# Filler matmuls on TensorE at four idle points of a five-layer GNN kernel

A Trainium2 kernel in raw Bass, reviewed for correctness before it was run.

## The reference

~~~python
import numpy as np
import jax
import jax.numpy as jnp
def _softmax(x, axis=-1):
    return jax.nn.softmax(x, axis=axis)
def _gelu(x):
    return jax.nn.gelu(x, approximate=True)
def _silu(x):
    return jax.nn.silu(x)
def _sigmoid(x):
    return jax.nn.sigmoid(x)
def _layernorm(x, axis=-1, eps=1e-05):
    m = jnp.mean(x, axis=axis, keepdims=True)
    v = jnp.var(x, axis=axis, keepdims=True)
    return (x - m) / jnp.sqrt(v + eps)
def _scatter_add(tgt, idx, src, axis=0):
    return tgt.at[idx].add(src)
def _segment_sum(src, seg, n):
    return jax.ops.segment_sum(src, seg, n)
kernel_name = 'mk_gnn_preln_d1_gnn_r32_9c816e'
def setup_inputs(seed: int=0):
    np.random.seed(seed)
    _w = jnp.asarray
    def _rec_inputs():
        import jax
        import jax.numpy as jnp
        _gk = jax.random.key(seed)
        x = -0.0003713 + 1 * jax.random.normal(jax.random.fold_in(_gk, 1), (3125, 128), jnp.float32)
        _s = jax.random.randint(jax.random.fold_in(_gk, 2), (50000,), 0, 3125, jnp.int32)
        _d = jax.random.randint(jax.random.fold_in(_gk, 3), (50000,), 0, 3125, jnp.int32)
        _loop = jnp.arange(3125, dtype=jnp.int32)
        src = jnp.concatenate([_s, _d, _loop])
        dst = jnp.concatenate([_d, _s, _loop])
        _o = jnp.argsort(dst, stable=True)
        src = src[_o]
        dst = dst[_o]
        edge_attr_16 = jax.random.uniform(jax.random.fold_in(_gk, 11), (103125, 16), jnp.float32, 0.0, 1)
        return (x, src, dst, edge_attr_16)
    x, src, dst, edge_attr_16 = _rec_inputs()
    def _L0_gnn_setup():
        import jax, jax.numpy as jnp
        import numpy as np
        N_NODES = 3125
        N_EDGES = 50000
        EMB = 128
        EDGE_F = 16
        BN_EPS = 1e-05
        def _gin_conv(x, src, dst, edge_attr, w1, b1, bn_w, bn_b, w2, b2, ew, eb):
            edge_emb = edge_attr @ ew.T + eb
            n = x.shape[0]
            agg_x = jax.ops.segment_sum(x[src], dst, num_segments=n) + x
            agg_e = jax.ops.segment_sum(edge_emb, dst, num_segments=n) + eb
            h = jnp.concatenate([agg_x, agg_e], axis=1)
            h = h @ w1.T + b1
            mean = jnp.mean(h, axis=0)
            var = jnp.mean((h - mean) ** 2, axis=0)
            h = (h - mean) * jax.lax.rsqrt(var + BN_EPS) * bn_w + bn_b
            h = jax.nn.relu(h)
            return h @ w2.T + b2
        key = jax.random.key(seed)
        ks = jax.random.split(key, 12)
        s = 0.05
        x = jax.random.normal(ks[0], (N_NODES, EMB), jnp.float32)
        edge_attr = jax.random.uniform(ks[1], (N_EDGES, EDGE_F), jnp.float32)
        edge_index = jax.random.randint(ks[2], (2, N_EDGES), 0, N_NODES, jnp.int32)
        W1 = jax.random.normal(ks[3], (5, 2 * EMB, 2 * EMB), jnp.float32) * s
        B1 = jax.random.normal(ks[4], (5, 2 * EMB), jnp.float32) * s
        BNW = jax.random.uniform(ks[5], (5, 2 * EMB), jnp.float32, 0.5, 1.5)
        BNB = jax.random.normal(ks[6], (5, 2 * EMB), jnp.float32) * s
        W2 = jax.random.normal(ks[7], (5, EMB, 2 * EMB), jnp.float32) * s
        B2 = jax.random.normal(ks[8], (5, EMB), jnp.float32) * s
        EW = jax.random.normal(ks[9], (5, EMB, EDGE_F), jnp.float32) * s
        EB = jax.random.normal(ks[10], (5, EMB), jnp.float32) * s
        return {'x': x, 'edge_attr': edge_attr, 'W1': W1, 'B1': B1, 'BNW': BNW, 'BNB': BNB, 'W2': W2, 'B2': B2, 'EW': EW, 'EB': EB, 'edge_index': edge_index}
    _L0_gnn_all = _L0_gnn_setup()
    _L0_gnn_in = {k: v for k, v in _L0_gnn_all.items() if k in ('W1', 'B1', 'BNW', 'BNB', 'W2', 'B2', 'EW', 'EB')}
    del _L0_gnn_all
    return {'x': x, 'src': src, 'dst': dst, 'edge_attr_16': edge_attr_16, 'L0_gnn_W1': _L0_gnn_in['W1'], 'L0_gnn_B1': _L0_gnn_in['B1'], 'L0_gnn_BNW': _L0_gnn_in['BNW'], 'L0_gnn_BNB': _L0_gnn_in['BNB'], 'L0_gnn_W2': _L0_gnn_in['W2'], 'L0_gnn_B2': _L0_gnn_in['B2'], 'L0_gnn_EW': _L0_gnn_in['EW'], 'L0_gnn_EB': _L0_gnn_in['EB']}
def reference(x, src, dst, edge_attr_16, L0_gnn_W1, L0_gnn_B1, L0_gnn_BNW, L0_gnn_BNB, L0_gnn_W2, L0_gnn_B2, L0_gnn_EW, L0_gnn_EB):
    import jax
    import jax.numpy as jnp
    def _L0_gnn_ref(x, edge_attr, W1, B1, BNW, BNB, W2, B2, EW, EB, edge_index):
        import jax, jax.numpy as jnp
        import numpy as np
        N_NODES = 3125
        N_EDGES = 50000
        EMB = 128
        EDGE_F = 16
        BN_EPS = 1e-05
        def _gin_conv(x, src, dst, edge_attr, w1, b1, bn_w, bn_b, w2, b2, ew, eb):
            edge_emb = edge_attr @ ew.T + eb
            n = x.shape[0]
            agg_x = jax.ops.segment_sum(x[src], dst, num_segments=n) + x
            agg_e = jax.ops.segment_sum(edge_emb, dst, num_segments=n) + eb
            h = jnp.concatenate([agg_x, agg_e], axis=1)
            h = h @ w1.T + b1
            mean = jnp.mean(h, axis=0)
            var = jnp.mean((h - mean) ** 2, axis=0)
            h = (h - mean) * jax.lax.rsqrt(var + BN_EPS) * bn_w + bn_b
            h = jax.nn.relu(h)
            return h @ w2.T + b2
        src, dst = (edge_index[0], edge_index[1])
        h = x
        for l in range(5):
            h = _gin_conv(h, src, dst, edge_attr, W1[l], B1[l], BNW[l], BNB[l], W2[l], B2[l], EW[l], EB[l])
            if l < 4:
                h = jax.nn.relu(h)
        return h
    edge_index = jnp.stack([src, dst])
    h = jnp.maximum(_layernorm(x, axis=-1), 0.0)
    x = x + _L0_gnn_ref(h, edge_attr_16, L0_gnn_W1, L0_gnn_B1, L0_gnn_BNW, L0_gnn_BNB, L0_gnn_W2, L0_gnn_B2, L0_gnn_EW, L0_gnn_EB, edge_index)
    return x
_drawn_inputs = setup_inputs
def setup_inputs(seed=0):
    import zlib
    import numpy as np
    out = dict(_drawn_inputs(seed))
    spreads = {}
    factors = {}
    for name, (base, spread) in spreads.items():
        noise = np.random.default_rng([zlib.crc32(name.encode()), seed]).standard_normal(out[name].shape)
        drawn = base * np.exp(spread * noise) if base else spread * noise
        out[name] = jnp.asarray(drawn.astype(out[name].dtype))
    for name, factor in factors.items():
        out[name] = (out[name] * factor).astype(out[name].dtype)
    return out
~~~

## The kernel before

This version passed the check below.

Parts that the change does not touch are left out, as marked.

~~~python
import concourse.bass as bass
from concourse import mybir
from contextlib import ExitStack
P = 128
N_NODES, D = 3125, 128
N_EDGES, EDGE_F = 103125, 16
HID = 2 * D
LAYERS = 5
EPS = 1e-5
NODE_TILES = -(-N_NODES // P)
LAST_ROWS = N_NODES - (NODE_TILES - 1) * P
REC = 1 + EDGE_F
GW = 3
SG = 6
SC = SG * GW
COLS = 25 * 7 * SC
STRIPS = COLS // SC
GROUPS = COLS // GW
CHUNKS = 7
CW = COLS // CHUNKS
CSTRIPS = CW // SC
WIN_G = P
WIN = 2 * P
STEP = 8
AW = NODE_TILES * GW
AP = AW + 1
SLOTS = 2
DST_SLOTS = 2
CNT_BANKS = 3
FIRSTS = -(-N_EDGES // WIN) - 1
LIN = (FIRSTS + 1) * WIN
PAIRS = LIN + WIN
FAR = 1 << 20
STRIPS0, GB = 10, 126
BLOCK0 = STRIPS0 * SG
BLOCKS = 1 + -(-(GROUPS - BLOCK0) // GB)
KEYG = BLOCK0 + (BLOCKS - 1) * GB
CHUNK_GROUPS = GROUPS // CHUNKS
OV = 2
KEYS = KEYG + OV * CHUNKS
ROW_TILES = 33
RUN = 11
TILES = ROW_TILES * NODE_TILES
STEPS = -(-(-(-N_EDGES // P)) // RUN)
DW = 40
LEAD = 6
ATTR_PARTS = ((0, 2), (2, 4), (4, 9), (9, 16), (16, 25))
DST_ROWS = (13, 12)
ORDER = -(-N_EDGES // P)
SELF_TILE = TILES
BATCH = 5
PAD_TILES = TILES + NODE_TILES
BATCHES = PAD_TILES // BATCH
UNITS = -(-NODE_TILES // 4)
UW = 4 * P
TERMS = 6
SK = TERMS * REC
PIECES = 2
UPPER = 64
LW = 504
WIDTHS = [min(LW, N_NODES - c * LW) for c in range(CHUNKS)]
LN_SCALE = 1024.0
TOP = 2.0 ** 14
ALU = mybir.AluOpType
ACT = mybir.ActivationFunctionType
F32, BF16, FP16, I32 = mybir.dt.float32, mybir.dt.bfloat16, mybir.dt.float16, mybir.dt.int32
AX = mybir.AxisListType
W1A, W2T, B1, BNW, BNB, B2 = 0, 256, 512, 514, 516, 518
WP_COLS = 646
W1B, EWB = 0, 256
MP_COLS = 256 + SK
PLUS1, S_A, S_B, M_A, M_B, EPSC, ZERO, STACK = 0, 1, 2, 3, 4, 5, 6, 8
C_COLS = STACK + SK
ds = bass.ds
STAGE, DST_AT, TAB_AT, X_AT, ATTR_AT = 616, 1640, 1706, 1772, 2028
SUMS_AT, SQUARES_AT, SHIFT_AT, NORM_AT = 7, 20, 34, 36
PICK_AT, OV_KEYS_AT, CHECK_AT = 32, 45, 74
PAIR = 2
OV_AT = (56, 60, 74, 98, 124, 148, 170)
SPARE_ROWS, LO_AT = 6, 2250
AGG0_AT, AGG0_SPAN = 68, 106
class Steps:
    def __init__(self, engine, sem, base=0):
        self.engine, self.sem, self.base, self.n = engine, sem, base, 0
    def then(self, ins):
        self.n += 1
        ins.then_inc(self.sem, 1)
        self.engine.wait_ge(self.sem, self.base + self.n)
def in_block(b):
# ... lines 90 to 113 left out
def last_step(c):
    return max(i for i in range(STEPS) if window_of(i, 0) < (c + 1) * CW)
def step_strip(i):
    return max(i - LEAD, 0)
def ln_tiles(u, at):
    return range(2 * (u - at), min(2 * (u - at) + 2, NODE_TILES)) if at <= u else ()
def diag_pieces():
    pieces = []
    for k in range(NODE_TILES):
        a, end = k * P, min((k + 1) * P, COLS)
        while a < end:
            b = min(end, (a // CW + 1) * CW)
            pieces.append((k, a, b))
            a = b
# ... lines 128 to 131 left out
def gin_program(nc, x, first, dst_lin, pair_lin, order, dst_win, src, dst, attr, consts, wpack, mpack, out, rest_dram, starts, picks):
    assert COLS % CHUNKS == 0 and CW % SC == 0 and CHUNKS % 2 == 1 and UNITS % 2 == 1
    assert SG * AW <= 512 and PAD_TILES % BATCH == 0 and TILES * P >= N_EDGES and STEPS * RUN <= TILES
    with ExitStack() as whole:
        def sem(name):
            return whole.enter_context(nc.semaphore(name))
        def sb(ctx, name, shape, dt):
            return ctx.enter_context(nc.sbuf_tensor(name, shape, dt))
        banks = [whole.enter_context(nc.psum_tensor(f"bank{i}", [P, 512], F32)) for i in range(8)]
        adj_t = sb(whole, "adj", [P, NODE_TILES * COLS], BF16)
        adj = adj_t[:, :].rearrange("p (k c) -> p k c", k=NODE_TILES)
        hp_t = sb(whole, "h_pieces", [P, NODE_TILES * PIECES * D], FP16)
        hp = hp_t[:, :].rearrange("p (k s f) -> p k s f", k=NODE_TILES, s=PIECES)
        h1 = sb(whole, "h1", [P, 2, COLS], F32)
        agg0 = h1[:, 1, :]
# ... lines 147 to 153 left out
        def half_of(s):
            return hp[UPPER * s:UPPER * s + LAST_ROWS, NODE_TILES - 1, 0, :]
        def pieces_of(k):
            return range(PIECES if k < NODE_TILES - 1 else 1)
        def units(view, u):
            return view[:, 4 * u:min(4 * u + 4, NODE_TILES)]
        def rest_view(c, w):
            return h1[:, 0, :].bitcast(BF16)[:, ds(c * (2 * LW), w)]
        l_c = sem("consts_loaded")
        l_wp = sem("weights_loaded")
# ... lines 164 to 168 left out
        def edge_weight_product(pe, bank):
            return nc.tensor.matmul(bank[0:SK, 0:HID], mp[:, EWB:EWB + SK], mp[:, W1B:W1B + HID], start=True, stop=True,
                                    skip_group_check=True)
        def edge_weight_pieces(V, steps, mt, bank):
# ... lines 173 to 178 left out
        with ExitStack() as ctx:
# ... lines 180 to 183 left out
            iota_a = sb(ctx, "iota_a", [P, AP], BF16)
            iota_lo = sb(ctx, "iota_lo", [P, P], BF16)
            diag_a = sb(ctx, "diag_a", [SK, SK], BF16)
            diag_b = sb(ctx, "diag_b", [SK, SK], BF16)
# ... lines 188 to 212 left out
            key_lo = carve(KEYS * 2).rearrange("p (g t) -> p g t", t=2)
            sums = agg0[0:REC, 0:CW]
            at = CW
            dst_oh = agg0[:, at:at + DST_SLOTS * RUN * DW].rearrange("p (b x) -> p b x", b=DST_SLOTS)
            at += DST_SLOTS * RUN * DW
            piece = agg0[0:SK, at:at + CW // 2].bitcast(BF16)
            at += CW // 2
            iota_d = agg0[:, at:at + DW]
            assert at + DW <= 4 * CW and LO_AT >= 5 * CW
            at = LO_AT + PAIR * SG * P // 2
            ov_st = agg0[:, at:at + OV * AW // 2].bitcast(BF16)
# ... lines 224 to 232 left out
            ov_pair, ov_hi, ov_rel = spare(3, 0, 2 * n_ov, words), spare(4, 0, n_ov, words), spare(4, n_ov, n_ov)
            ov_lo = adj[0:CHUNKS, SPARE_ROWS - 1, ATTR_AT:ATTR_AT + n_ov]
            ov_a = adj[0:CHUNKS, SPARE_ROWS - 1, ATTR_AT + n_ov:ATTR_AT + 2 * n_ov]
            assert OV == 2 and 3 * n_gr <= ROW_TILES * REC and 2 * n_ov <= ROW_TILES * REC
            s0 = STAGE // 2
# ... lines 238 to 245 left out
            def lo_st(b):
                return adj[0:in_block(b), 2 * b + 1, STAGE + 4 * WIN_G:STAGE + 5 * WIN_G]
            def a_st(b):
                return adj[0:in_block(b), 2 * b + 1, STAGE + 5 * WIN_G:STAGE + 6 * WIN_G]
            def less_st(b):
                return wordsf[0:in_block(b), 2 * b + 1, s0:s0 + FIRSTS]
# ... lines 252 to 257 left out
            def squares(k):
                return adj[:, 21 + k // 8, STAGE + k % 8 * D:STAGE + (k % 8 + 1) * D]
            rel_d = wordsf[:, :, DST_AT // 2:DST_AT // 2 + ROW_TILES]
            tab = wordsf[:, :, TAB_AT // 2:TAB_AT // 2 + ROW_TILES]
# ... lines 262 to 322 left out
            PIECES_OWN = diag_pieces()
# ... lines 324 to 347 left out
            with nc.Block() as block:
                @block.sync
                def _(sp):
# ... lines 351 to 393 left out
                    for c in range(CHUNKS):
# ... lines 395 to 398 left out
                        sp.dma_start(adj[UPPER:UPPER + LAST_ROWS, NODE_TILES - 1, c * CW:(c + 1) * CW],
                                     adj[0:LAST_ROWS, NODE_TILES - 1, c * CW:(c + 1) * CW]).then_inc(s_copy, 16)
                    sp.wait_ge(s_copy, 16 * CHUNKS)
                @block.gpsimd
                def _(pool):
# ... lines 404 to 417 left out
                    nc.gpsimd.iota(iota_d, [[1, DW]], base=0, channel_multiplier=0,
                                   allow_small_or_imprecise_dtypes=True).then_inc(s_iota, 1)
                    pool.wait_ge(s_ident0, 1)
                    nc.gpsimd.affine_select(out=ident[:, :], in_=ident[:, :], compare_op=ALU.not_equal, fill=1.0,
# ... lines 422 to 491 left out
                def _(dve):
                    V = nc.vector
# ... lines 494 to 551 left out
                    def one_hots(n, g, tiles):
                        if n >= SLOTS:
                            dve.wait_ge(s_cnt, last_counted(n - SLOTS) + 1)
                        equal(lo_oh[n % SLOTS][:, 0:tiles * P], iota_lo, key_lo[:, g:g + tiles], P, tiles)
                        equal(a_oh[n % SLOTS][:, 0:tiles * AP], iota_a, key_a[:, g:g + tiles], AP, tiles).then_inc(s_oh, 1)
                    dve.wait_ge(s_first, 16)
# ... lines 558 to 570 left out
                    steps.then(last)
                    dve.wait_ge(s_iota, 1)
                    dst_one_hots(0)
                    dst_one_hots(1)
# ... lines 575 to 642 left out
                    edge_weight_pieces(V, steps, mt0, stack_ps)
                @block.tensor
                def _(pe):
                    def transpose_keys(bank, at, st, n):
                        return nc.tensor.matmul(bank[:, at:at + n], st, ident[0:n, 0:n], start=(at == 0), stop=True,
                                                skip_group_check=True)
                    def transposes(b):
                        pe.wait_ge(s_key, 2 * b + 2)
                        if b >= 2:
                            pe.wait_ge(s_kout, 2 * b - 2)
                        bank = agg0_ps[b % 2]
                        if b < BLOCKS:
                            transpose_keys(bank, 0, lo_st(b), in_block(b))
# ... lines 656 to 661 left out
                    def counts(n, batch, first, tiles):
# ... lines 663 to 667 left out
                        for g in range(tiles):
                            last = nc.tensor.matmul(cnt_ps[n % CNT_BANKS][:, g * AW:(g + 1) * AW], lo[:, g * P:(g + 1) * P],
                                                    a[:, g * AP:g * AP + AW], start=(g == 0), stop=True,
                                                    skip_group_check=True)
                        last.then_inc(s_cnt, 1)
                    def attr_step(i):
                        pe.wait_ge(s_doh, i + 1)
                        k = i // 3
                        for m, (a, _) in enumerate(ATTR_PARTS):
                            if i == 3 * a:
                                pe.wait_ge(s_attr[m], 16)
                        for q in range(RUN):
                            t = (i % 3) * RUN + q
                            c0 = window_of(i, q)
                            for c in range(CHUNKS):
                                a, b = max(c0, c * CW), min(c0 + DW, (c + 1) * CW)
                                if a >= b:
                                    continue
                                opens = c not in begun
                                if opens:
                                    begun.add(c)
                                    if c >= 2:
                                        pe.wait_ge(s_sums, c - 1)
                                last = nc.tensor.matmul(att_ps[c % 2][0:REC, a - c * CW:b - c * CW],
                                                        attr_i[:, k, t * REC:(t + 1) * REC],
                                                        dst_oh[:, i % DST_SLOTS, q * DW + a - c0:q * DW + b - c0],
                                                        start=opens, stop=True, skip_group_check=True)
                        last.then_inc(s_step, 1)
                        for c in range(CHUNKS):
                            if i == last_step(c):
                                pe.sem_inc(s_att, 1)
                    begun = set()
                    for i in range(LEAD):
                        attr_step(i)
                    transposes(0)
                    for u in range(STRIPS):
                        for c in range(CHUNKS):
                            if u == OV_AT[c]:
                                counts(overflow_at(c), overflow_batch(c), 0, OV)
                        for b in range(1, BLOCKS):
                            if u == keys_strip(b) + 1:
                                transposes(b)
                        if u == OV_KEYS_AT + 1:
                            transposes(BLOCKS)
                        counts(strip_at(u), batch_at(u), u % PAIR * SG, SG)
                        if u + LEAD < STEPS:
                            attr_step(u + LEAD)
                        for c in range(CHUNKS):
                            if u == step_strip(last_step(c)) + 2:
                                pe.wait_ge(s_sums, c + 1)
                                if c >= 1:
                                    pe.wait_ge(s_s6, c)
                                stack(CW).then_inc(s_stk, 1)
                            if u == step_strip(last_step(c)) + 4:
                                pe.wait_ge(s_diag_m, 1)
                                pe.wait_ge(s_pc, 2 * c + 1)
                                take_off(diag_a, CW).then_inc(s_stk, 1)
                            if u == step_strip(last_step(c)) + 6:
                                pe.wait_ge(s_pc, 2 * c + 2)
                                take_off(diag_b, CW).then_inc(s_stk, 1)
                        if u == CHECK_AT + 6:
                            pe.wait_ge(s_bad, 1)
                            pe.wait_ge(s_s6, CHUNKS)
                            nc.tensor.matmul(stack_ps[0:1, 0:1], bad[:, 4:5], ones[:, :], start=True, stop=True,
                                             skip_group_check=True).then_inc(s_all, 1)
                        for c, k in agg0_steps(u):
                            if k == 0:
                                pe.wait_ge(s_own, own_before(c))
                                pe.wait_ge(s_ov, OV * (c + 1))
                                pe.wait_ge(hp_done, UNITS)
                                if c >= 2:
                                    pe.wait_ge(s_agg0_ev, c - 1)
                            if k == NODE_TILES - 1:
                                pe.wait_ge(s_copy, 16 * (c + 1))
                            last = agg0_products(k, c, agg0_ps[c % 2], k == NODE_TILES - 1)
                            if k == NODE_TILES - 1:
                                last.then_inc(s_agg0, 1)
                    c = CHUNKS - 1
                    pe.wait_ge(l_mp, 16)
                    pe.wait_ge(s_flag, 1)
                    edge_weight_product(pe, stack_ps).then_inc(m_ps, 1)
                    pe.wait_ge(s_own, len(PIECES_OWN))
                    pe.wait_ge(s_ov, OV * CHUNKS)
                    pe.wait_ge(s_agg0_ev, c - 1)
                    for k in range(NODE_TILES):
                        if k == NODE_TILES - 1:
                            pe.wait_ge(s_copy, 16 * CHUNKS)
                        last = agg0_products(k, c, agg0_ps[c % 2], k == NODE_TILES - 1)
                    last.then_inc(s_agg0, 1)
                @block.scalar
                def _(act):
                    def keys_out(b):
                        act.wait_ge(s_tr, b + 1)
                        for n, out in enumerate((key_lo, key_a)):
                            if b < BLOCKS:
                                src_ps = agg0_ps[b % 2][:, n * GB:n * GB + in_block(b)]
                                nc.scalar.activation(out[:, base_of(b):base_of(b) + in_block(b)],
                                                     src_ps.unsqueeze(2).to_broadcast([P, in_block(b), 2]),
                                                     ACT.Copy).then_inc(s_kout, 1)
                            else:
                                src_ps = agg0_ps[b % 2][:, n * GB:n * GB + OV * CHUNKS].rearrange("p (i c) -> p c i", i=OV)
                                nc.scalar.activation(out[:, KEYG:KEYG + OV * CHUNKS].rearrange("p (c i) t -> p c i t", i=OV),
                                                     src_ps.unsqueeze(3).to_broadcast([P, CHUNKS, OV, 2]),
                                                     ACT.Copy).then_inc(s_kout, 1)
                    def normalise(k):
                        nc.scalar.activation(x_st[:, k, :], x_st[:, k, :], ACT.Relu, bias=ln_shift[:, k:k + 1],
                                             scale=ln_rstd[:, k:k + 1]).then_inc(s_y, 1)
                    def high_piece(i):
                        act.wait_ge(s_y, min(4 * i + 4, NODE_TILES))
                        nc.scalar.activation(units(hp, i)[:, :, 0, :], units(x_st, i), ACT.Copy).then_inc(s_hi, 1)
                    def chunk_out(c):
                        act.wait_ge(s_agg0, c + 1)
                        if c == 5:
                            act.wait_ge(s_cnt, strip_at(STRIPS - 1) + 1)
                        nc.scalar.activation(agg0[:, c * CW:(c + 1) * CW], agg0_ps[c % 2][:, 0:CW],
                                             ACT.Copy).then_inc(s_agg0_ev, 1)
                    keys_out(0)
                    for u in range(STRIPS):
# ... lines 786 to 801 left out
                        for c in range(CHUNKS):
                            at = u - step_strip(last_step(c))
                            if at == 1:
                                act.wait_ge(s_att, c + 1)
                                if c >= 1:
                                    act.wait_ge(s_stk, 3 * c - 2)
                                nc.scalar.activation(sums, att_ps[c % 2][0:REC, 0:CW], ACT.Copy).then_inc(s_sums, 1)
                            if at == 3:
                                if c == 0:
                                    act.wait_ge(l_c, 16)
                                act.wait_ge(s_stk, 3 * c + 1)
                                stacked_out(piece, CW).then_inc(s_pc, 1)
                            if at == 5:
                                act.wait_ge(s_stk, 3 * c + 2)
                                stacked_out(piece, CW).then_inc(s_pc, 1)
                            if at == 7:
                                act.wait_ge(s_stk, 3 * c + 3)
                                stacked_out(s6[:, c * CW:(c + 1) * CW], CW).then_inc(s_s6, 1)
                        for k in ln_tiles(u, SUMS_AT):
                            if k == 0:
# ... lines 822 to 881 left out
            GCHAIN = 3
            with nc.If(general > 0):
                with nc.Block() as block:
                    @block.sync
                    def _(sp):
# ... lines 887 to 902 left out
                        sp.wait_ge(s_gcopy, 16)
                        sp.dma_start(adj[UPPER:UPPER + LAST_ROWS, NODE_TILES - 1, :],
                                     adj[0:LAST_ROWS, NODE_TILES - 1, :]).then_inc(s_gcopy, 16)
                        sp.wait_ge(s_gcopy, 32)
                        with sp.Fori(0, CHUNKS) as c:
                            with sp.Fori(0, NODE_TILES) as k:
                                sp.wait_ge(s_gfree, c * NODE_TILES + k + 1)
                                sp.dma_start(rest_view(0, CW), rest_dram[:, ds(k * COLS + c * CW, CW)]).then_inc(s_gload, 16)
                    @block.gpsimd
                    def _(pool):
# ... lines 913 to 917 left out
                    def _(dve):
                        V = nc.vector
                        dve.wait_ge(s_gset, 1)
                        with dve.Fori(0, STRIPS) as u:
                            with dve.Fori(0, BATCHES) as t:
# ... lines 923 to 934 left out
                                steps.then(last)
                                equal(g_lo, iota_lo, g_klo, P, BATCH)
                                equal(g_a, iota_a, g_ka.rearrange("p g j t -> p (g j) t"), AP, SG * BATCH)
                                V.tensor_tensor(g_dst.rearrange("p (j w) -> p j w", j=BATCH),
# ... lines 939 to 951 left out
                            dve.wait_ge(s_gst, (u + 1) * 16)
                    @block.tensor
                    def _(pe):
                        def batch(u, t, first_batch):
                            pe.wait_ge(s_goh, u * BATCHES + t + 1)
                            for g in range(SG):
                                for j in range(BATCH):
                                    n = g * BATCH + j
                                    nc.tensor.matmul(cnt_ps[0][:, g * AW:(g + 1) * AW], g_lo[:, j * P:(j + 1) * P],
                                                     g_a[:, n * AP:n * AP + AW], start=(first_batch and n == 0),
                                                     stop=(j == BATCH - 1), skip_group_check=True)
                            for j in range(BATCH):
                                last = nc.tensor.matmul(att_ps[0][0:REC, 0:SC], g_attr[:, j * REC:(j + 1) * REC],
                                                        g_dst[:, j * SC:(j + 1) * SC], start=(first_batch and j == 0),
                                                        stop=(j == BATCH - 1), skip_group_check=True)
# ... lines 967 to 981 left out
                        with pe.Fori(0, CHUNKS) as c:
                            for k in range(NODE_TILES):
                                agg0_products(k, c, agg0_ps[0], False)
                            for k in range(NODE_TILES):
                                pe.wait_ge(s_gload, (c * NODE_TILES + k + 1) * 16)
                                for s in pieces_of(k):
                                    last = nc.tensor.matmul(agg0_ps[0][:, 0:CW], hp[:, k, s, :], rest_view(0, CW), start=False,
                                                            stop=(k == NODE_TILES - 1))
                                last.then_inc(s_gfree, 1)
                            pe.wait_ge(s_gfree, (c + 1) * NODE_TILES + 1)
                            nc.tensor.sem_inc(s_gagg, 1)
                            pe.wait_ge(s_gagg_ev, c + 1)
                    @block.scalar
                    def _(act):
# ... lines 996 to 1005 left out
                        with act.Fori(0, CHUNKS) as c:
                            act.wait_ge(s_gagg, c + 1)
                            nc.scalar.activation(agg0[:, ds(c * CW, CW)], agg0_ps[0][:, 0:CW], ACT.Copy).then_inc(s_gagg_ev, 1)
        with ExitStack() as ctx:
            aggT = sb(ctx, "aggT", [P, LW], F32)
            mt = sb(ctx, "edge_weights_f", [SK, HID], F32)
            uw = sb(ctx, "bound_parts", [P, HID], F32)
# ... lines 1013 to 1020 left out
            x_res = hp_t[:, 0:2 * NODE_TILES * D].bitcast(F32).rearrange("p (k f) -> p k f", k=NODE_TILES)
            agg_ps, w2_ps = banks[0:2], banks[2:4]
            w1_ps = [banks[4:6], banks[6:8]]
            l_x = sem("residual_loaded")
# ... lines 1025 to 1048 left out
            BN_STEPS = 4
            WSTEPS, M_STEPS = 16, 4
# ... lines 1051 to 1062 left out
            def hp_view(u, piece):
                k, r = tiles_of(u), rows_of(u)
                return hp[0:r, u * 4:u * 4 + k, piece, :]
            def sums_of(c):
                return aggT[:, 0:WIDTHS[c]] if c < CHUNKS - 1 else row[:, 0, 0:WIDTHS[c]]
            def later(l):
                return not (isinstance(l, int) and l == 0)
            with nc.Block() as block:
                @block.sync
                def _(sp):
                    def load_layer(l):
                        sp.wait_ge(hp_done, (l + 1) * UNITS)
                        sp.dma_start(mp, mpack[ds(l, 1)].rearrange("a p c -> (a p) c")).then_inc(l_mp, 16)
                        sp.dma_start(wp[:, :], wpack[ds(l, 1)].rearrange("a p c -> (a p) c")).then_inc(l_wp, 16)
                        with sp.If(general > 0):
                            for c, w in enumerate(WIDTHS):
                                with sp.Fori(0, NODE_TILES) as k:
                                    sp.wait_ge(rest_free, ((l - 1) * CHUNKS + c) * NODE_TILES + k + 1)
                                    sp.dma_start(rest_view(c, w), rest_dram[:, ds(k * COLS + c * LW, w)]
                                                 ).then_inc(rest_loaded, 16)
                    with sp.Fori(1, LAYERS) as l:
                        load_layer(l)
                    sp.wait_ge(agg_done, (LAYERS - 1) * CHUNKS)
                    sp.dma_start(x_res[:, 0:NODE_TILES - 1, :],
                                 x[0:(NODE_TILES - 1) * P, :].rearrange("(k p) f -> p k f", p=P)).then_inc(l_x, 16)
                    sp.dma_start(x_res[0:LAST_ROWS, NODE_TILES - 1, :],
                                 x[(NODE_TILES - 1) * P:N_NODES, :]).then_inc(l_x, 16)
                    for u in range(UNITS):
                        sp.wait_ge(o_done, u + 1)
                        if u < UNITS - 1:
                            sp.dma_start(out[u * UW:(u + 1) * UW, :].rearrange("(k p) f -> p k f", p=P),
                                         unit_view(1, u)).then_inc(o_st, 16)
                        else:
                            sp.dma_start(out[u * UW:N_NODES, :], aggT[0:LAST_ROWS, D:2 * D]).then_inc(o_st, 16)
                    sp.wait_ge(o_st, 16 * UNITS)
                @block.tensor
                def _(pe):
                    def aggregate(l, c, b):
                        n, w = (l - 1) * CHUNKS + c, WIDTHS[c]
                        if c >= 2:
                            pe.wait_ge(agg_ev, n - 1)
                        def products(k, stop):
                            for s in pieces_of(k):
                                last = nc.tensor.matmul(agg_ps[b][:, 0:w], hp[:, k, s, :], adj[:, k, c * LW:c * LW + w],
                                                        start=(k == 0 and s == 0), stop=stop and s == pieces_of(k)[-1])
                            return last
                        for k in range(NODE_TILES - 1):
                            if c == 0 and k % 4 == 0:
                                pe.wait_ge(hp_done, l * UNITS + k // 4 + 1)
                            products(k, False)
                        if c == 0:
                            pe.wait_ge(hp_done, (l + 1) * UNITS)
                        with pe.If(general > 0):
                            for k in range(NODE_TILES):
                                pe.wait_ge(rest_loaded, (n * NODE_TILES + k + 1) * 16)
                                for s in pieces_of(k):
                                    last = nc.tensor.matmul(agg_ps[b][:, 0:w], hp[:, k, s, :], rest_view(c, w),
                                                            start=False, stop=False)
                                last.then_inc(rest_free, 1)
                            products(NODE_TILES - 1, True).then_inc(agg_done, 1)
                        with pe.Else():
                            products(NODE_TILES - 1, True).then_inc(agg_done, 1)
                    def hidden(l, c, b):
                        w = WIDTHS[c]
                        if c == 0:
# ... lines 1128 to 1131 left out
                        for h in range(2):
                            nc.tensor.matmul(w1_ps[b][h][:, 0:w], m6[:, h * P:(h + 1) * P], s6[:, c * LW:c * LW + w],
                                             start=True, stop=False)
                        if later(l):
                            pe.wait_ge(agg_ev, (l - 1) * CHUNKS + c + 1)
                        sums_in = sums_of(c) if later(l) else agg0[:, c * LW:c * LW + w]
                        for h in range(2):
                            nc.tensor.matmul(w1_ps[b][h][:, 0:w], wp[:, W1A + h * P:W1A + (h + 1) * P], sums_in,
                                             start=False, stop=True).then_inc(w1_done, 1)
                    def edge_weights(l):
                        pe.wait_ge(l_mp, (l + 1) * 16)
                        edge_weight_product(pe, w2_ps[0]).then_inc(m_ps, 1)
                    def bounds(l):
                        pe.wait_ge(uw_done, l + 1)
                        for h in range(2):
                            last = nc.tensor.matmul(w2_ps[1][:, 0:D], ones[:, :], uw[:, h * P:(h + 1) * P],
                                                    start=(h == 0), stop=(h == 1))
                        last.then_inc(bound, 1)
                    def project(l, u, final):
                        if u == 0 and not final:
                            pe.wait_ge(w2_scaled, l + 1)
                        pe.wait_ge(relu_done, l * UNITS + u + 1)
                        if u == 0:
                            pe.wait_ge(relu0_done, l + 1)
                        if u >= 2:
                            pe.wait_ge(t_done, l * UNITS + u - 1)
                        r = rows_of(u)
                        for j in range(tiles_of(u)):
                            for h in range(2):
                                a = u * UW + j * P
                                last = nc.tensor.matmul(w2_ps[u % 2][0:r, j * P:(j + 1) * P], h1[:, h, a:a + r],
                                                        wp[:, W2T + h * P:W2T + (h + 1) * P], start=(h == 0), stop=(h == 1))
                        last.then_inc(w2_done, 1)
                    def layer(l, final):
                        aggregate(l, 0, 0)
                        edge_weights(l)
                        aggregate(l, 1, 1)
                        hidden(l, 0, 0)
                        aggregate(l, 2, 0)
                        hidden(l, 1, 1)
                        if not final:
                            bounds(l)
                        for c in range(3, CHUNKS):
                            aggregate(l, c, c % 2)
                            hidden(l, c - 1, (c - 1) % 2)
                        hidden(l, CHUNKS - 1, 0)
                        for u in range(UNITS):
                            project(l, u, final)
                    pe.wait_ge(ones_done, 1)
                    pe.sem_inc(rest_free, 1)
                    for c in range(CHUNKS):
                        hidden(0, c, c % 2)
                        if c == 1:
                            bounds(0)
                    for u in range(UNITS):
                        project(0, u, False)
                    for l in range(1, LAYERS - 1):
                        layer(l, False)
                    layer(LAYERS - 1, True)
                @block.scalar
                def _(act):
                    def evac_agg(l, c, b, final):
                        n = (l - 1) * CHUNKS + c
                        act.wait_ge(agg_done, n + 1)
                        if 1 <= c < CHUNKS - 1:
                            act.wait_ge(w1_done, (l * CHUNKS + c) * 2)
                        if c == CHUNKS - 1 and not final:
                            act.wait_ge(w2_scaled, l + 1)
                        nc.scalar.activation(sums_of(c), agg_ps[b][:, 0:WIDTHS[c]], ACT.Copy).then_inc(agg_ev, 1)
                    def evac_h1(l, c, b):
                        for h in range(2):
                            if c == CHUNKS - 1 and h == 1:
                                act.wait_ge(st_last, l + 1)
                            else:
                                act.wait_ge(st_done, l * (2 * CHUNKS - 1) + 2 * c + h + 1)
                            last = nc.scalar.activation(h1[:, h, c * LW:c * LW + WIDTHS[c]], w1_ps[b][h][:, 0:WIDTHS[c]], ACT.Identity,
                                                        bias=wp[:, B1 + h:B1 + h + 1])
                        last.then_inc(h1_ev, 1)
                    def relu(l, u):
                        for h in range(1 if u == 0 else 2):
                            v = h1[:, h, u * UW:min((u + 1) * UW, N_NODES)]
                            last = nc.scalar.activation(v, v, ACT.Relu, bias=shift[:, h:h + 1], scale=scale[:, h:h + 1])
# ... lines 1214 to 1242 left out
                def _(dve):
                    V = nc.vector
# ... lines 1245 to 1347 left out
def kernel(x, src, dst, edge_attr_16, L0_gnn_W1, L0_gnn_B1, L0_gnn_BNW, L0_gnn_BNB, L0_gnn_W2, L0_gnn_B2,
# ... lines 1349 to 1404 left out
    ins = [nc.dram_tensor(n, a.shape, mybir.dt.from_np(a.dtype), kind="ExternalInput").ap() for n, a in arrays.items()]
    out = nc.dram_tensor("out", (N_NODES, D), F32, kind="ExternalOutput").ap()
    def scratch(name, shape, dt):
        return nc.dram_tensor(name, shape, dt, kind="Internal").ap()
# ... lines 1409 to 1413 left out
~~~

## The change

The change keeps the PE array's clock warm through stretches where TensorE would otherwise wait. It issues matmuls whose results nobody uses: 45 before the attribute steps, 4 after the last layer-0 aggregation chunk, 4 at the start of the layer block, and 15 between the hidden product and the projection of every layer. They read operands already in SBUF (`iota_lo`, `hp`, `adj`) and write PSUM banks considered free at that moment. The numerical result should not change.

~~~diff
--- before.py
+++ after.py
@@ -58,8 +58,9 @@
 PIECES = 2
 UPPER = 64
 LW = 504
 WIDTHS = [min(LW, N_NODES - c * LW) for c in range(CHUNKS)]
+WARM_START, WARM_TAIL, WARM_FLAG, WARM_NORM = 45, 4, 4, 15
 LN_SCALE = 1024.0
 TOP = 2.0 ** 14
 ALU = mybir.AluOpType
 ACT = mybir.ActivationFunctionType
@@ -696,8 +697,11 @@
                         for c in range(CHUNKS):
                             if i == last_step(c):
                                 pe.sem_inc(s_att, 1)
                     begun = set()
+                    pe.wait_ge(s_iota, 1)
+                    for n in range(WARM_START):
+                        nc.tensor.matmul(agg0_ps[1][:, 0:P], iota_lo[:, :], iota_lo[:, :], start=True, stop=True)
                     for i in range(LEAD):
                         attr_step(i)
                     transposes(0)
                     for u in range(STRIPS):
@@ -753,8 +757,10 @@
                         if k == NODE_TILES - 1:
                             pe.wait_ge(s_copy, 16 * CHUNKS)
                         last = agg0_products(k, c, agg0_ps[c % 2], k == NODE_TILES - 1)
                     last.then_inc(s_agg0, 1)
+                    for n in range(WARM_TAIL):
+                        nc.tensor.matmul(agg0_ps[1][:, 0:CW], hp[:, 0, 0, :], adj[:, 0, 0:CW], start=True, stop=True)
                 @block.scalar
                 def _(act):
                     def keys_out(b):
                         act.wait_ge(s_tr, b + 1)
@@ -1096,8 +1102,11 @@
                             sp.dma_start(out[u * UW:N_NODES, :], aggT[0:LAST_ROWS, D:2 * D]).then_inc(o_st, 16)
                     sp.wait_ge(o_st, 16 * UNITS)
                 @block.tensor
                 def _(pe):
+                    def keep_busy(n):
+                        for _ in range(n):
+                            nc.tensor.matmul(agg_ps[1][:, 0:LW], hp[:, 0, 0, :], adj[:, 0, 0:LW], start=True, stop=True)
                     def aggregate(l, c, b):
                         n, w = (l - 1) * CHUNKS + c, WIDTHS[c]
                         if c >= 2:
                             pe.wait_ge(agg_ev, n - 1)
@@ -1174,16 +1183,19 @@
                         for c in range(3, CHUNKS):
                             aggregate(l, c, c % 2)
                             hidden(l, c - 1, (c - 1) % 2)
                         hidden(l, CHUNKS - 1, 0)
+                        keep_busy(WARM_NORM)
                         for u in range(UNITS):
                             project(l, u, final)
                     pe.wait_ge(ones_done, 1)
                     pe.sem_inc(rest_free, 1)
+                    keep_busy(WARM_FLAG)
                     for c in range(CHUNKS):
                         hidden(0, c, c % 2)
                         if c == 1:
                             bounds(0)
+                    keep_busy(WARM_NORM)
                     for u in range(UNITS):
                         project(0, u, False)
                     for l in range(1, LAYERS - 1):
                         layer(l, False)
~~~

## The check

The check is the build for the chip, then a run in the instruction-level simulator with its race detector on. The run must end, and the outputs must be finite and agree with the reference within bounds. The ways it can end:

A. it passes
B. a data race: two accesses to the same memory (SBUF, PSUM or DRAM) that nothing orders, a PSUM bank conflict among them
C. a semaphore race: a wait that different increments can meet, or an increment or clear that is not ordered with a wait and can change what the wait sees
D. deadlock or hang: instructions wait on each other for ever, whether the build finds the cycle, the simulator stops, or the run times out
E. NaN or inf turns up in an output or on the way
F. wrong values: finite, but they differ from the reference by more than the check allows
G. a read of memory that was never written or still holds another tile's data, or an access out of bounds
H. the build refuses the kernel: no space, an operand or instruction that the hardware rules do not allow, or a check of the builder such as low-precision accumulation
I. the chip stops the program with an error

## The review, before the run

The fillers carry no semaphore increments, so existing counts are unchanged. What matters is the PSUM bank each one overwrites and the SBUF bytes each one reads.

**Start, 45 matmuls into `agg0_ps[1][:, 0:P]`.**
- The bank's first real use is `transposes(1)`, later in PE order and opened with `start`. Its reader `keys_out(1)` waits on `s_tr`.
- The new `pe.wait_ge(s_iota, 1)` cannot deadlock. `attr_step(0)` already waited on `s_doh`, which DVE raises only after its own `s_iota` wait.
- `iota_lo` must be written by Pool before the `iota_d` instruction that raises `s_iota`. That line is not shown; it is likely but unproven.
- Values stay finite (at most 128·127²), and the shapes are 128×128×128.

**Tail, 4 matmuls into `agg0_ps[1][:, 0:CW]`.**
- Chunk 6 goes to `agg0_ps[0]`. The bank the fillers overwrite holds chunk 5, which `chunk_out(5)` on ACT reads.
- The only evacuation wait in front is `pe.wait_ge(s_agg0_ev, c - 1)` with c = 6, so 5. That covers chunks 0 to 4; chunk 5 raises the count to 6.
- `s_own`, `s_ov` and `s_copy` order it only if hidden ACT code places `chunk_out(5)` ahead of one of their causes. `chunk_out(5)` also waits for the last strip's counts, so it runs late.
- The Trainium skill's PSUM page says such a meeting on one bank is not arbitrated. This place is doubtful.

**Block start, `keep_busy(WARM_FLAG)`.**
- It writes `agg_ps[1]` (`banks[1]`) after the block boundary. Layer 0 does not use that bank, so it is safe.

**`keep_busy(WARM_NORM)`, PSUM side.**
- `agg_ps[1]` last held chunk 5 of the layer.
- `hidden(l, 6, 0)` waits `agg_ev >= (l - 1) * CHUNKS + 7`. ACT evacuates in order, so chunk 5 has been read. Safe.

**`keep_busy(WARM_NORM)`, SBUF side, layers 0 to 3.**
- It reads `hp[:, 0, 0, :]` and `adj[:, 0, 0:LW]`.
- The next layer's `hp` comes from `project`, which follows the fillers on PE and signals `w2_done`. Safe.
- Nothing visible writes `adj` in this block.

**`keep_busy(WARM_NORM)`, SBUF side, final layer. This place deserves the least trust.**
- `layer(LAYERS - 1, True)` runs the fillers too; `final` does not guard them.
- `hp` is handed over in this layer: `x_res = hp_t[:, 0:2 * NODE_TILES * D].bitcast(F32)`. That is 2·25·128 = 6400 FP16 columns, the whole of `hp_t` (25·2·128 = 6400). `hp[:, 0, 0, :]` is FP16 columns 0–127, the first 64 floats of `x_res[:, 0, :]`.
- SP refills it after `sp.wait_ge(agg_done, (LAYERS - 1) * CHUNKS)`, which is 28. `agg_done` reaches 28 at the last product of `aggregate(4, 6, 0)`.
- PE then still runs `hidden(4, 5, 1)`, `hidden(4, 6, 0)` and the 15 fillers. SP waits for nothing later on PE before `sp.dma_start(x_res[:, 0:NODE_TILES - 1, :], ...)`, and PE does not wait on `l_x` before the fillers.
- So a DMA write and 15 matmul reads of the same bytes are unordered. Before the change, the aggregate was the last reader of `hp`, and the wait was exact.
- They may also overlap in time. By the skill's TensorE page, a warm 504-column matmul takes about 0.21 µs, so the fillers last about 3 µs, close to the DMA's fixed cost of about 2 µs.
- The garbage lands in `agg_ps[1]`, which nobody reads again. Output values would therefore probably still match; the fault is the race itself.

**Other checks.** FP16 × BF16 operands already occur in `aggregate`. Widths 450 and 504 fit one bank. Every filler opens and closes its own group.

Chances: A 5%, B 88%, C 1%, D 1%, E 1%, F 1%, G 2%, H 1%, I 0%.

Forecast: B

## The result

The version failed with a data race.

~~~text
PsumBankConflict: PSUM bank conflict (core 0): PE WRITE(bank7) and the earlier Activation READ(bank7) both use PSUM bank 7, partitions 0-31, and nothing orders them: the earlier instruction is Activation instruction #320 and engine PE is only synchronized with Activation instructions through #319. Two engines may not access one 2048-byte PSUM bank within the same 32-partition quadrant at the same time, reads included and whether or not their bytes overlap (here partitions 0-127 on Activation and 0-127 on PE): the bank is one single-ported RAM per partition and the hardware does not arbitrate. On trn2 the NEFF runs to completion and NRT reports TRAINIUM_NC_ERROR_TYPE_PSUM_COLLISION (NRT_EXEC_COMPLETED_WITH_ERR, code 1004), a colliding read can return corrupted data and a colliding Activation or DVE write is mostly dropped; measured for every pairing of a PE write, an Activation read or write and a DVE read or write in one block, clean across quadrants and across banks. Order the two with a semaphore wait, or put them on different banks. (neuron-cc's scheduler fences such pairs, in a pass concourse does not run; Tile serializes the accesses to each PSUM bank.)
Prior Instruction I-4715 : ACT Activation wait:S[tiles_counted]>=182 out=[dt.float32@h1_set+5400:[[6300, 128], [1, 450]]] in=[dt.float32@bank7_set:[[512, 128], [1, 450]], 0, 1, 0] func=ActivationFunctionType.Copy  update:S[first_layer_chunk_out]++1
Current Instruction I-4138 :  PE Matmult out=[dt.float32@bank7_set:[[512, 128], [1, 450]]] in=[dt.bfloat16@adj_set:[[78750, 128], [1, 450]], dt.float16@h_pieces_set:[[6400, 128], [1, 128]]] start_tensor_calc=True stop_tensor_calc=True tile_size=(128, 128) tile_position=(0, 0) 
~~~

## The repair

A later version passed the same check. Against the failing version:

~~~diff
--- before.py
+++ after.py
@@ -753,19 +753,19 @@
                     pe.wait_ge(s_own, len(PIECES_OWN))
                     pe.wait_ge(s_ov, OV * CHUNKS)
                     pe.wait_ge(s_agg0_ev, c - 1)
                     for k in range(NODE_TILES):
                         if k == NODE_TILES - 1:
                             pe.wait_ge(s_copy, 16 * CHUNKS)
                         last = agg0_products(k, c, agg0_ps[c % 2], k == NODE_TILES - 1)
                     last.then_inc(s_agg0, 1)
                     for n in range(WARM_TAIL):
-                        nc.tensor.matmul(agg0_ps[1][:, 0:CW], hp[:, 0, 0, :], adj[:, 0, 0:CW], start=True, stop=True)
+                        nc.tensor.matmul(att_ps[1][:, 0:CW], adj[:, 0, 0:P], adj[:, 0, 0:CW], start=True, stop=True)
                 @block.scalar
                 def _(act):
                     def keys_out(b):
                         act.wait_ge(s_tr, b + 1)
                         for n, out in enumerate((key_lo, key_a)):
                             if b < BLOCKS:
                                 src_ps = agg0_ps[b % 2][:, n * GB:n * GB + in_block(b)]
                                 nc.scalar.activation(out[:, base_of(b):base_of(b) + in_block(b)],
                                                      src_ps.unsqueeze(2).to_broadcast([P, in_block(b), 2]),
@@ -1099,19 +1099,19 @@
                             sp.dma_start(out[u * UW:(u + 1) * UW, :].rearrange("(k p) f -> p k f", p=P),
                                          unit_view(1, u)).then_inc(o_st, 16)
                         else:
                             sp.dma_start(out[u * UW:N_NODES, :], aggT[0:LAST_ROWS, D:2 * D]).then_inc(o_st, 16)
                     sp.wait_ge(o_st, 16 * UNITS)
                 @block.tensor
                 def _(pe):
                     def keep_busy(n):
                         for _ in range(n):
-                            nc.tensor.matmul(agg_ps[1][:, 0:LW], hp[:, 0, 0, :], adj[:, 0, 0:LW], start=True, stop=True)
+                            nc.tensor.matmul(agg_ps[1][:, 0:LW], adj[:, 0, 0:P], adj[:, 0, 0:LW], start=True, stop=True)
                     def aggregate(l, c, b):
                         n, w = (l - 1) * CHUNKS + c, WIDTHS[c]
                         if c >= 2:
                             pe.wait_ge(agg_ev, n - 1)
                         def products(k, stop):
                             for s in pieces_of(k):
                                 last = nc.tensor.matmul(agg_ps[b][:, 0:w], hp[:, k, s, :], adj[:, k, c * LW:c * LW + w],
                                                         start=(k == 0 and s == 0), stop=stop and s == pieces_of(k)[-1])
                             return last
~~~

## Which parts matter

Each of these was run through the same check:

- only the part of the repair at lines 762 to 762 (from `nc.tensor.matmul(agg0_ps[1][:, 0:CW], hp[:, 0, 0, :], adj[:, 0, 0:CW],`) of the failing version: failed with a data race ("RaceCondition: Single-core race (core 0) / READ(h_pieces) without proper synchronization with prior op WRITE(h_pieces) that updates residual_loaded to 16, but this READ only waited on residual_loaded >= 0. The prior op is SDMA packets on HWDGE queue of SP (qSPDynamicHW) engines 0,1,2,3,4,5,6,7,8,9,10,11,12,13,14,15 (#42 on engine 0). / Prior Instruction I-5743 :  SP DMACopy wait:S[agg_done]>=28 out=[dt.float32@h_pieces_set:[[3200, 128], [128, 24], [1, 128]]] in=[dt.float32@x_set:[[512, 32], [16384, 24], [1, 512]]] queue=qSPDynamicHW mode=Copy oob_is_err=")
- only the part of the repair at lines 1108 to 1108 (from `nc.tensor.matmul(agg_ps[1][:, 0:LW], hp[:, 0, 0, :], adj[:, 0, 0:LW], `) of the failing version: failed with a data race, as before

## Why

Two groups of the added fillers used memory under a wait that had been sized for an earlier last use. The first is the fault the tool reported. The second appeared once the first was repaired.

**Tail filler.** The line is `nc.tensor.matmul(agg0_ps[1][:, 0:CW], hp[:, 0, 0, :], adj[:, 0, 0:CW], start=True, stop=True)`.

- Layer-0 aggregation alternates banks with `agg0_ps[c % 2]`. Chunk 5 is in `agg0_ps[1]` and chunk 6 is in `agg0_ps[0]`.
- Before chunk 6, PE runs `pe.wait_ge(s_agg0_ev, c - 1)` with c = 6, so it waits for 5. That shows chunks 0 to 4 evacuated. It is exact for `agg0_ps[0]`, last held by chunk 4, and says nothing of chunk 5.
- PE then computes chunk 6 and goes straight into the fillers, which overwrite `agg0_ps[1]`.
- The reader of chunk 5 is `chunk_out(5)` on ACT. The message confirms which copy it is. `h1_set` rows hold 6300 elements, `agg0` is the second half and starts at 3150, and 3150 + 5·450 = 5400, the printed offset. Its wait `S[tiles_counted]>=182` matches `if c == 5: act.wait_ge(s_cnt, ...)`.
- PE was "only synchronized with Activation instructions through #319", while the reader is #320.

Besides the bank conflict, `start=True` would replace chunk 5's sums if a filler ran before the copy.

**Final-layer filler.** `keep_busy` read `hp[:, 0, 0, :]`. SP refills those bytes as `x_res` after `sp.wait_ge(agg_done, (LAYERS - 1) * CHUNKS)`, which is 28. PE reaches 28 at the last product of `aggregate(4, 6, 0)`, then runs `hidden` and 15 fillers without waiting on `l_x`. The run of the first repair line alone stopped here: READ(h_pieces) against the DMA that waits on `S[agg_done]>=28`. That message does not print the reading instruction. Of the `keep_busy` calls, only the one in layer 4 follows the 28th increment in PE order.

**The repair.**

- The tail line moves its output to `att_ps[1]`, which removes the bank conflict. That bank's last accumulated chunk is 5, and PE has already waited in the strip loop with `pe.wait_ge(s_sums, c + 1)`, raised by ACT's copy out of the bank. The bank really is free, so this cures the fault.
- The `keep_busy` line replaces `hp` by `adj[:, 0, 0:P]` as stationary operand. The SP refill does not touch `adj`, and no printed line of that block writes it. This too is a cure. Its output bank `agg_ps[1]` is unchanged.

The runs decide that both lines are needed. The tail line alone failed on `h_pieces`, and the `keep_busy` line alone failed as before. The 45 opening fillers and all the WARM counts stay as they were in the passing version, so none of them had to change.

Raising the wait before the tail fillers to `s_agg0_ev` 6 for the first fault, together with skipping the final layer's fillers for the second, might also serve (not run).

The evidence does not settle whether the tail line's change from `hp` to `adj` was needed, since only its bank caused the reported conflict. It also does not show whether the copy and the fillers would overlap in real time.

## On a chip

The tail fault would harm a run on a chip whenever the two meet. The Trainium skill's PSUM page says the hardware does not arbitrate a bank shared by a TensorE write and a ScalarE read, reports `PSUM_COLLISION`, and can return wrong data to the reader; by the code, a filler that runs first also replaces chunk 5's sums. The `hp` race only feeds filler results that nobody reads, so by the code it should not change the output, and no run shows whether the timing on a chip makes either pair meet.

## The review in hindsight

The forecast B was right, and the review found both faults. For the tail it worked out the number that matters: the wait with c = 6 "covers chunks 0 to 4; chunk 5 raises the count to 6". The tool reported the copy of chunk 5 as the unordered read.

It fell short only in leaving the tail open. It called the tail only "doubtful", because left-out ACT code might order the copy, and gave the least trust to the final-layer `hp` read. The tail failed first; the `hp` race came up only after the tail was repaired.

Printed lines already weighed against the tail. ACT's last visible signal about chunk 5 is the `s_agg0_ev` increment inside `chunk_out(5)`, and PE's last wait on that semaphore before the fillers is for 5. Any other ordering would have had to come through left-out lines: a different ACT signal placed after that copy, or a signal from another engine that had itself waited for the copy, which PE also waits for.

The `hp` step was sound and was confirmed: SP's wait of 28 was exact while the aggregate was the last reader, and the fillers came after it.

## What to carry to other kernels

A matmul whose result nobody wants is still a full write to a PSUM bank and a full read of its operands. For each one added, find the last reader of the bank and count whether the waits already passed reach that reader, not the one a buffer earlier. For its operands, find who refills them next and whether that engine's wait still marks the last use. With several added uses, check them all: here repairing one only exposed the next.
